# A change to a kernel

A Trainium2 kernel in raw Bass. Each change is traced through the code before it is run; then its result is given, and at the end why.

## The inputs

The reference program's inputs, by name, type and shape:

~~~text
L0_attn_hidden_states: float32 [8, 512, 512]
L0_attn_w_qkv: float32 [1536, 512]
L0_attn_w_o: float32 [512, 512]
L0_ffn_gate_W_packed: int32 [4096, 256]
L0_ffn_gate_scales: float32 [4096, 16]
L0_ffn_up_W_packed: int32 [4096, 256]
L0_ffn_up_scales: float32 [4096, 16]
L0_ffn_down_W_packed: int32 [512, 2048]
L0_ffn_down_scales: float32 [512, 128]
~~~

## The kernel

This version passes the check below. Parts that the changes do not touch are left out, as marked.

~~~python
import concourse.bass as bass
from concourse import mybir
F32 = mybir.dt.float32
F32R = mybir.dt.float32r
I32 = mybir.dt.int32
F16 = mybir.dt.float16
ALU = mybir.AluOpType
ACT = mybir.ActivationFunctionType
P = 128
BATCH, SEQ, HID = 8, 512, 512
HEADS = 16
HD = HID // HEADS
# ... lines 13 to 15 left out
KC = HID // P
TT = SEQ // P
GROUPS = HEADS // 4
TOK = BATCH * SEQ
MASKED = -1e30
PCOL = [0, 128, 384, 768]
TCOL = [0, 512, 896, 1280]
# ... lines 23 to 26 left out
class Plan:
    def __init__(self, nc):
        self.nc, self.at, self.where = nc, (nc.sbuf_base + 63) // 64 * 64, {}
    def __call__(self, name, shape, dtype, over=None, skip=0):
# ... lines 31 to 33 left out
        offset = self.where[over] + skip if over else self.at
        if not over:
            self.at += (size + 31) // 32 * 32
        self.where[name] = offset
        return self.nc.alloc_sbuf_tensor_at(name, shape, dtype, offset=offset)
def wait_apart(eng, passed, semaphore, value):
    eng.wait_ge(semaphore, value)
    eng.sem_inc(passed, 1)
def f32(ap):
    return ap.bitcast(F32)
def attention_phase(nc, bank, xT_dram, x_dram, wqkvT, woT, tri, ident_dram, x1_dram, x1T_dram, qk_dram):
    plan = Plan(nc)
    w_h = plan("w_h", [P, KC, 3 * HID], F32R)
    w_l = plan("w_l", [P, KC, 3 * HID], F32R)
    wo_h = plan("wo_h", [P, KC, HID], F32R)
    wo_l = plan("wo_l", [P, KC, HID], F32R)
    x_h = plan("x_h", [P, KC, SEQ], F32R)
    x_l = plan("x_l", [P, KC, SEQ], F32R)
    xs = plan("xs", [P, 2, SEQ], F32)
    qk_stage = plan("qk_stage", [P, 2, SEQ], F32)
    q_st = plan("q_st", [P, 2, 4, SEQ], F32R)
    k_st = plan("k_st", [P, 2, 4, SEQ], F32R)
    v_pad = plan("v_pad", [P, TT, HEADS, P], F32R)
    probs = plan("probs", [P, 4, PW], F32)
    w_stage = plan("w_stage", [P, 2, 4 * HID], F32, over="probs")
    pT_h = plan("pT_h", [P, TW], F32R)
    pT_l = plan("pT_l", [P, TW], F32R)
    lo_part = plan("lo_part", [64, SEQ], F32)
    a_sum = plan("a_sum", [P, SEQ], F32)
    a_h = plan("a_h", [P, KC, SEQ], F32R)
    a_l = plan("a_l", [P, KC, SEQ], F32R)
    y = plan("y", [P, TT, HID], F32)
    x1_stage = plan("x1_stage", [P, 2, 2, SEQ], F32)
    mask = plan("mask", [P, SEQ], F32)
    ident = plan("ident", [P, P], F32)
    neg_max = plan("neg_max", [P, 4, TT], F32)
    row_sum = plan("row_sum", [P, 4, TT], F32)
    row_inv = plan("row_inv", [P, 4, TT], F32)
    stats = plan("stats", [P, TT, 6], F32)
    mean_var = plan("mean_var", [P, TT, 2], F32)
    var_eps = plan("var_eps", [P, TT], F32)
    neg_half = plan("neg_half", [P, TT], F32)
    newton = plan("newton", [P, TT], F32)
    rstd = plan("rstd", [P, TT], F32)
    assert plan.at <= nc.sbuf_usable_end, plan.at
    proj_bank, s_bank, t_bank, o_bank = bank[0:2], bank[2:4], bank[4:6], bank[6:8]
    sem = lambda name: nc.alloc_semaphore("a_" + name)
# ... lines 81 to 85 left out
    x_high, x_split = sem("x_high"), sem("x_split")
    proj_done, proj_high, proj_free = sem("proj_done"), sem("proj_high"), sem("proj_free")
    qk_written = sem("qk_written")
    stack_loaded = [sem("stack_loaded0"), sem("stack_loaded1")]
    s_done, s_masked = sem("s_done"), sem("s_masked")
    exp_done, inv_done, norm_done = sem("exp_done"), sem("inv_done"), sem("norm_done")
    t_done, t_high, t_free = sem("t_done"), sem("t_high"), sem("t_free")
    pv_done, o_low, o_free = sem("pv_done"), sem("o_low"), sem("o_free")
    a_high, a_split = sem("a_high"), sem("a_split")
    y_loaded, y_stat, y_agg = sem("y_loaded"), sem("y_stat"), sem("y_agg")
    var_done, pow_done, newton_step, x1_done = sem("var_done"), sem("pow_done"), sem("newton_step"), sem("x1_done")
# ... lines 97 to 103 stand in the diff
        return (b * HEADS - (lag - s), s - lag + HEADS) if prev else None
    def pair_in(b, s, cur, prev):
        if s % 2:
            return None
        if s >= LAG_PAIR:
# ... lines 109 to 130 stand in the diff
                placed.setdefault(s, []).append((kind, n, use, high))
# ... lines 132 to 137 stand in the diff
    def use_base(b, cur, prev):
        if not prev:
            return PRE
# ... lines 141 to 153 stand in the diff
        with eng.Fori(1, BATCH - 1) as b:
            body(b, True, True, True)
        body(BATCH - 1, True, True, False)
        body(BATCH, False, True, False)
    SLOTS = HEADS
    block = nc.Block()
    with block as block:
        @block.sync
        def _(sp):
            def load_x(b, c):
                if c >= 2:
                    sp.wait_ge(x_split, b * KC + (c - 1))
                sp.dma_start(xs[:, c % 2, :], xT_dram[c * P:(c + 1) * P, bass.ts(b, SEQ)]).then_inc(x_loaded[c % 2], 16)
# ... lines 167 to 173 stand in the diff
                        part = j % 2 if which == 0 else j // 2
                        src = qk_dram[c % 2, which][:, part, :].rearrange("(g p) t -> p g t", g=4)
                        sp.dma_start(f32(dst[32 * j:32 * j + 32, c % 2, :, :]), src).then_inc(stack_loaded[c % 2], 16)
            load_x(0, 0)
            load_x(0, 1)
            for c in range(KC):
                if c >= 2:
                    sp.wait_ge(w_split, 2 * (c - 1))
                sp.dma_start(w_stage[:, c % 2, 0:3 * HID], wqkvT[c * P:(c + 1) * P, :]).then_inc(w_loaded[c % 2], 16)
                sp.dma_start(w_stage[:, c % 2, 3 * HID:], woT[c * P:(c + 1) * P, :]).then_inc(w_loaded[c % 2], 16)
            load_x(0, 2)
            load_x(0, 3)
            sp.dma_start(mask[:], tri).then_inc(const_loaded, 16)
            sp.dma_start(ident[:], ident_dram).then_inc(const_loaded, 16)
# ... lines 188 to 194 stand in the diff
                    for kind, c, use, _ in todo.get(s, []):
                        if kind in "qk":
# ... lines 197 to 212 stand in the diff
                    for t in X1T_SLOTS.get(s, ()):
                        if prev:
                            wait_apart(sp, passed, t_free, x1T_use(b, t, cur) + 3)
                            tok = (b - 1) * SEQ + t * P
                            for part in range(2):
# ... lines 218 to 224 stand in the diff
                        sp.dma_start(y[:], x_dram[bass.ts(b, SEQ), :].rearrange("(t p) h -> p t h", p=P)).then_inc(y_loaded, 16)
            batches(sp, body)
            sp.wait_ge(x1_stored, BATCH * 16)
            for stored in x1T_stored:
# ... lines 229 to 255 stand in the diff
                g, st = s % 4, s // 4 % 2
                n = max(P * (k + 1), FULL_RATE)
                pe.matmul(s_bank[k % 2][:, 0:n], q_st[:, st, g, k * P:(k + 1) * P], k_st[:, st, g, 0:n],
                          start=True, stop=True).then_inc(s_done, 1)
            def transpose_probs(use, count, h, k):
                if k == 0:
                    pe.wait_ge(norm_done, count * TT + TT)
                pe.wait_ge(t_free, use + 1)
                for i in range(k, TT):
                    last = pe.transpose(t_bank[k % 2][:, (i - k) * P:(i - k + 1) * P],
                                        probs[:, h % 4, PCOL[i] + k * P:PCOL[i] + (k + 1) * P], ident[:])
                last.then_inc(t_done, 1)
            def values(use, h, k):
                pe.wait_ge(t_free, use + 3)
                n = max(SEQ - k * P, FULL_RATE)
                out = o_bank[h // 2 % 2][:, SEQ - n:SEQ]
                col = TCOL[k] + SEQ - k * P - n
                pe.matmul(out, v_pad[:, k, h, :], pT_h[:, col:col + n],
                          start=(h % 2 == 0 and k == 0), stop=False, skip_group_check=True)
                pe.matmul(out, v_pad[:, k, h, :], pT_l[:, col:col + n],
                          start=False, stop=(h % 2 == 1 and k == TT - 1), skip_group_check=True).then_inc(pv_done, 1)
            def transpose_x1(use, t):
                pe.wait_ge(t_free, use + 1)
                for c in range(KC):
                    first = c // 2 * 256 + c % 2
                    last = pe.transpose(t_bank[t % 2][:, c * P:(c + 1) * P], y[:, t, first:first + 255:2], ident[:])
                last.then_inc(t_done, 1)
# ... lines 283 to 290 stand in the diff
                for s in range(SLOTS):
                    if cur and s % 4 == 0:
                        c = s // 4
                        pe.wait_ge(stack_loaded[c % 2], b * 256 + (c // 2 + 1) * 128)
# ... lines 295 to 305 stand in the diff
                                    pe.wait_ge(o_free, b * 8 + ((s - LAG_PV) // 2 + 1))
                                else:
                                    pe.wait_ge(o_free, b * 8 - ((LAG_PV - s) // 2 - 1))
                            use = (t_use(b, s - 1, k, cur, prev) if s else
                                   t_use(b - 1, SLOTS - 1, k, True, not isinstance(b, int) or b > 1))
                            values(use, v_head[1], k)
                        if t_head:
                            transpose_probs(t_use(b, s, k, cur, prev), *t_head, k)
                    if s == 9 and prev:
                        pe.wait_ge(x1_done, b * TT)
# ... lines 316 to 327 stand in the diff
            def copy(out, in_):
                return act.activation(out, in_, ACT.Copy)
            def x_part(b, c):
                act.wait_ge(x_loaded[c % 2], b * 32 + (c // 2 * 16 + 16))
                copy(x_h[:, c, :], xs[:, c % 2, :]).then_inc(x_high, 1)
            def project_high(nth, parity, kind, n, sent):
                act.wait_ge(proj_done, nth + 1)
                if kind in "qk":
                    act.wait_ge(qk_written, sent * 16)
                    copy(qk_stage[:, 0, :].bitcast(F32R), proj_bank[parity][:, :]).then_inc(proj_high, 1)
                else:
                    first = HEADS // 2 if kind == "v_second" else 0
                    v = proj_bank[parity][:, 0:HID // 2].rearrange("p (g e d) -> p e g d", e=2, d=HD)
                    dst = v_pad[:, n, first:first + HEADS // 2, :].rearrange("p (g e) n -> p e g n", e=2)
                    copy(dst[:, 0, :, 0:HD], v[:, 0, :, :])
                    copy(dst[:, 1, :, HD:2 * HD], v[:, 1, :, :]).then_inc(proj_high, 1)
            x_part(0, 0)
            x_part(0, 1)
            for c in range(KC):
                act.wait_ge(w_loaded[c % 2], 32 * (c // 2 + 1))
                copy(w_h[:, c, :], w_stage[:, c % 2, 0:3 * HID]).then_inc(w_high, 1)
                copy(wo_h[:, c, :], w_stage[:, c % 2, 3 * HID:]).then_inc(w_high, 1)
            x_part(0, 2)
            x_part(0, 3)
            act.wait_ge(zeroed, 1)
            for i, (kind, c) in enumerate((("q", 0), ("k", 0), ("q", 1), ("k", 1))):
                project_high(2 * i, 0, kind, c, i)
                project_high(2 * i + 1, 1, "v_first", i, None)
            def body(b, cur, prev, nxt):
                base, todo = use_base(b, cur, prev), projections(cur, prev, nxt)
                sent = b * 8 + 4
                for s in range(SLOTS):
                    e_head, t_head = head_in(b, s, LAG_EXP, cur, prev), head_in(b, s, LAG_T, cur, prev)
                    v_head, pair = head_in(b, s, LAG_PV, cur, prev), pair_in(b, s, cur, prev)
                    for k in range(TT):
                        if e_head:
                            count, h = e_head
                            n = P * (k + 1)
                            act.wait_ge(s_masked, count * TT + (k + 3))
# ... lines 367 to 369 left out
                        if t_head:
                            n = SEQ - k * P
                            act.wait_ge(t_done, t_use(b, s, k, cur, prev) + 1)
                            if v_head:
                                act.wait_ge(pv_done, v_head[0] * TT + (k + 1))
                            copy(pT_h[:, TCOL[k]:TCOL[k] + n], t_bank[k % 2][:, 0:n]).then_inc(t_high, 1)
                        if k == 0 and pair:
                            count, p = pair
# ... lines 378 to 383 stand in the diff
                            act.wait_ge(x1T_stored[t % 2], b * 64 - (64 - t // 2 * 32 - STORED_CREDIT))
                            copy(x1_stage[:, t % 2, 0, :].bitcast(F32R), t_bank[t % 2][:, :]).then_inc(t_high, 1)
                    group = group_in(b, s, cur, prev)
                    if group:
# ... lines 388 to 407 stand in the diff
            def low(out, whole, high):
                return dve.tensor_tensor(out, whole, high, ALU.subtract)
            dve.sem_inc(proj_free, CREDIT)
            dve.sem_inc(t_free, CREDIT)
            dve.sem_inc(s_masked, CREDIT)
            dve.sem_inc(o_free, CREDIT)
            for n in x1T_stored:
                dve.sem_inc(n, STORED_CREDIT)
            dve.memset(neg_half[:], -0.5)
            def x_part(b, c):
                dve.wait_ge(x_high, b * KC + (c + 1))
                low(x_l[:, c, :], xs[:, c % 2, :], f32(x_h[:, c, :])).then_inc(x_split, 1)
            x_part(0, 0)
            x_part(0, 1)
            for c in range(KC):
                dve.wait_ge(w_high, 2 * c + 1)
                low(w_l[:, c, :], w_stage[:, c % 2, 0:3 * HID], f32(w_h[:, c, :])).then_inc(w_split, 1)
                dve.wait_ge(w_high, 2 * c + 2)
                low(wo_l[:, c, :], w_stage[:, c % 2, 3 * HID:], f32(wo_h[:, c, :])).then_inc(w_split, 1)
            x_part(0, 2)
            x_part(0, 3)
            def project_low(high, parity, kind, n):
                dve.wait_ge(proj_high, high + 1)
                if kind in "qk":
                    low(qk_stage[:, 1, :].bitcast(F32R), proj_bank[parity][:, :], qk_stage[:, 0, :]).then_inc(proj_free, 1)
                else:
                    first = HEADS // 2 if kind == "v_second" else 0
                    v = proj_bank[parity][:, 0:HID // 2].rearrange("p (g e d) -> p e g d", e=2, d=HD)
                    dst = v_pad[:, n, first:first + HEADS // 2, :].rearrange("p (g e) n -> p e g n", e=2)
                    low(dst[:, 0, :, 64:64 + HD], v[:, 0, :, :], f32(dst[:, 0, :, 0:HD]))
                    low(dst[:, 1, :, 64 + HD:P], v[:, 1, :, :], f32(dst[:, 1, :, HD:2 * HD])).then_inc(proj_free, 1)
            for i, (kind, c) in enumerate((("q", 0), ("k", 0), ("q", 1), ("k", 1))):
                project_low(2 * i, 0, kind, c)
                project_low(2 * i + 1, 1, "v_first", i)
            dve.wait_ge(const_loaded, 32)
            def add_residual(b, use, parity, t):
                if t == 0:
                    dve.wait_ge(y_loaded, b * 16)
                dve.wait_ge(proj_done, use + 1)
                dve.tensor_tensor(y[:, t, :], proj_bank[parity][:, :], y[:, t, :], ALU.add).then_inc(proj_free, 1)
                dve.wait_ge(proj_free, use + 3)
                dve.bn_stats(stats[:, t, :], y[:, t, :]).then_inc(y_stat, 1)
                wait_apart(dve, passed, y_stat, b * TT - (TT - 1 - t))
                dve.bn_aggr(mean_var[:, t, :], stats[:, t, :]).then_inc(y_agg, 1)
            def body(b, cur, prev, nxt):
                base, todo = use_base(b, cur, prev), projections(cur, prev, nxt)
                for s in range(SLOTS):
                    n_head, t_head = head_in(b, s, LAG_NORM, cur, prev), head_in(b, s, LAG_T, cur, prev)
                    pair, group = pair_in(b, s, cur, prev), group_in(b, s, cur, prev)
                    if n_head:
                        count, h = n_head
                        dve.wait_ge(exp_done, count * TT + TT)
                        dve.reciprocal(row_inv[:, h % 4, :], row_sum[:, h % 4, :]).then_inc(inv_done, 1)
                    for k in range(TT):
                        if cur:
                            n = P * (k + 1)
                            if k == 0 and (s >= 4 or prev):
                                before = (t_use(b, s - 1, TT, cur, prev) if s else
                                          t_use(b - 1, SLOTS - 1, TT, True, not isinstance(b, int) or b > 1))
                                dve.wait_ge(t_done, before)
                            wait_apart(dve, passed, s_done, (b * HEADS + s) * TT + (k + 1))
                            dve.tensor_tensor_reduce(
                                probs[:, s % 4, PCOL[k]:PCOL[k] + n], s_bank[k % 2][:, 0:n], mask[:, SEQ - n:SEQ],
                                -SCALE, 3.0e38, ALU.add, ALU.min, neg_max[:, s % 4, k:k + 1]).then_inc(s_masked, 1)
                        if t_head:
                            n = SEQ - k * P
                            dve.wait_ge(t_high, t_use(b, s, k, cur, prev) + 1)
                            low(pT_l[:, TCOL[k]:TCOL[k] + n], t_bank[k % 2][:, 0:n],
                                f32(pT_h[:, TCOL[k]:TCOL[k] + n])).then_inc(t_free, 1)
                        if k == 0 and pair:
# ... lines 478 to 487 stand in the diff
                            low(x1_stage[:, t % 2, 1, :].bitcast(F32R), t_bank[t % 2][:, :],
                                x1_stage[:, t % 2, 0, :]).then_inc(t_free, 1)
                    if group:
# ... lines 491 to 507 stand in the diff
                        dve.scalar_tensor_tensor(newton[:, :], newton[:, :], -0.5, rstd[:, :], ALU.mult,
                                                 ALU.mult).then_inc(newton_step, 1)
                        dve.wait_ge(newton_step, b * 3 - 1)
                        dve.scalar_tensor_tensor(rstd[:, :], newton[:, :], 1.5, rstd[:, :], ALU.add,
                                                 ALU.mult).then_inc(newton_step, 1)
                        dve.wait_ge(newton_step, b * 3)
                        for t in range(TT):
                            dve.tensor_scalar(y[:, t, :], y[:, t, :], mean_var[:, t, 0:1], rstd[:, t:t + 1],
                                              ALU.subtract, ALU.mult).then_inc(x1_done, 1)
            batches(dve, body)
        @block.gpsimd
        def _(pool):
            pool.memset(f32(pT_h[:]), 0.0)
            pool.memset(f32(pT_l[:]), 0.0)
            pool.memset(f32(v_pad[:]), 0.0).then_inc(zeroed, 1)
# ... lines 523 to 528 stand in the diff
                        for k in range(TT):
# ... lines 530 to 538 stand in the diff
NS = TOK // SUPER
ST = SUPER // TILE
SUB = TILE // P
GW = 256
NG = MLP // GW
STEPS = NG * ST
UNITS = 3
BLOCK = 32
C1, C2 = 0.7978845608028654, 0.044715
def feed_forward_phase(nc, bank, x1_dram, x1T_dram, packed, scales, out_dram):
    plan = Plan(nc)
    x_h = plan("bx_h", [P, KC, SUPER], F32R)
    x_l = plan("bx_l", [P, KC, SUPER], F32R)
    acc = plan("acc", [P, SUPER // P, HID], F32)
    wg = [plan(f"wg_{n}", [P, 2, KC, GW], F32R) for n in "hl"]
    wu = [plan(f"wu_{n}", [P, 2, KC, GW], F32R) for n in "hl"]
    wd = [plan(f"wd_{n}", [P, 2, 2, HID], F32R) for n in "hl"]
# ... lines 556 to 564 left out
    var_eps = plan("bvar_eps", [P, SUPER // P], F32)
    std = plan("bstd", [P, SUPER // P], F32)
    rstd = plan("brstd", [P, SUPER // P], F32)
    neg_mean = plan("neg_mean", [P, SUPER // P], F32)
    assert plan.at <= nc.sbuf_usable_end, plan.at
    g_bank, u_bank, d_bank = bank[0:2], bank[2:4], bank[4:8]
    sem = lambda name: nc.alloc_semaphore("b_" + name)
# ... lines 572 to 582 left out
    var_done, std_done, rstd_done = sem("var_done"), sem("std_done"), sem("rstd_done")
    out_made = sem("out_made")
    passed = sem("passed")
# ... lines 586 to 603 left out
    def weight_part(part, u, w, n):
        if u == 2:
            return wd[part][:, w, n, :]
        return (wg, wu)[u][part][:, w, n:KC:2, :]
# ... lines 608 to 610 left out
    with block as block:
        @block.sync
        def _(sp):
            def load_x(st, t):
                sp.wait_ge(u_done, st * (2 * STEPS) + (2 * t + 2))
                for part, dst in enumerate((x_h, x_l)):
                    src = x1T_dram[part].rearrange("(c p) t -> p c t", p=P)[:, :, bass.ds(st * SUPER + t * TILE, TILE)]
                    sp.dma_start(f32(dst[:, :, t * TILE:(t + 1) * TILE]), src).then_inc(x_loaded[t], 16)
            def load_acc(st, t):
                sp.wait_ge(out_stored[t], st * 16 + OUT_CREDIT)
                src = x1_dram[bass.ds(st * SUPER + t * TILE, TILE), :].rearrange("(a p) h -> p a h", p=P)
                sp.dma_start(acc[:, t * SUB:(t + 1) * SUB, :], src).then_inc(acc_loaded[t], 16)
            def load_unit(number, group, u, parity):
                sp.wait_ge(w_made, number * 2 + 2)
                loaded = unit_loaded[parity]
                if u < 2:
                    cols = bass.ts(group, GW)
                    sp.dma_start(half(codes[:, parity, :], u),
                                 packed[u][:, cols].rearrange("(c p) n -> p c n", p=P)).then_inc(loaded, 16)
                    for c in range(2):
                        src = scales[u][c * 8:(c + 1) * 8, cols].unsqueeze(1).broadcast_to([8, 16, GW])
                        sp.dma_start(scale[:, parity, c * GW:(c + 1) * GW], src).then_inc(loaded, 16)
                else:
                    sp.dma_start(codes[:, parity, :], packed[2][bass.ts(group, P), :]).then_inc(loaded, 16)
                    src = scales[2][bass.ts(group, 8), :].unsqueeze(1).broadcast_to([8, 16, HID])
                    sp.dma_start(scale[:, parity, :], src).then_inc(loaded, 32)
            for u in range(UNITS):
                load_unit(u, 0, u, u % 2)
            def body(st, group, pairs, all_steps, j, first):
                if first and j == 0:
                    for t in range(ST):
                        load_x(st, t)
# ... lines 643 to 646 left out
            def tail(st):
                for t in range(ST):
                    sp.wait_ge(out_made, st * (SUPER // P) + (t + 1) * SUB)
                    dst = out_dram[bass.ds(st * SUPER + t * TILE, TILE), :].rearrange("(a p) h -> p a h", p=P)
                    sp.dma_start(dst, acc[:, t * SUB:(t + 1) * SUB, :]).then_inc(out_stored[t], 16)
            steps(sp, tail, body)
            for t in range(ST):
                sp.wait_ge(out_stored[t], NS * 16 + OUT_CREDIT)
        @block.tensor
        def _(pe):
            def three(out, a, b, c, count, at, bt):
                pe.matmul(out, at(a[0]), bt(b[0]), start=(c == 0), stop=False)
                pe.matmul(out, at(a[0]), bt(b[1]), start=False, stop=False)
                return pe.matmul(out, at(a[1]), bt(b[0]), start=False, stop=(c == count - 1))
            def gate_up(step, w, t):
                for m in range(2):
                    pe.wait_ge(hid_done, step * 2 + (m + 1))
                    for weights, out, done in ((wg, g_bank[m], g_done), (wu, u_bank[m], u_done)):
                        for c in range(KC):
                            last = three(out[:, :], weights, (x_h, x_l), c, KC,
                                         lambda x: x[:, w, c, m * P:(m + 1) * P],
                                         lambda x: x[:, c, t * TILE:(t + 1) * TILE])
                        last.then_inc(done, 1)
            def down(step, w, parity):
                pe.wait_ge(inter_split, step * 2 + (2 + SPLIT_CREDIT))
                for q in range(SUB):
                    pe.wait_ge(d_added, step * SUB + (q + 1))
                    for m in range(2):
                        last = three(d_bank[q][:, :], inter, wd, m, 2,
                                     lambda x: x[:, parity, m, q * P:(q + 1) * P],
                                     lambda x: x[:, w, m, :])
                    last.then_inc(d_done, 1)
            def body(st, group, pairs, all_steps, j, first):
                g, t = j // ST, j % ST
                if first and g == 0:
# ... lines 682 to 685 left out
                if not (first and j == 0):
# ... lines 687 to 693 left out
        def _(act):
# ... lines 695 to 700 left out
            def body(st, group, pairs, all_steps, j, first):
                for m in range(2):
                    use = (all_steps + j) * 2 + m
                    h = hid[:, m, :]
                    act.wait_ge(g_done, use + 1)
                    act.wait_ge(inter_split, use + 1)
                    act.activation(h, g_bank[m][:, :], ACT.Square, scale=C2 ** 0.5).then_inc(square_done, 1)
                    act.wait_ge(poly_done, use + 1)
# ... lines 709 to 711 left out
                    act.wait_ge(hid_done, use + (1 + HID_CREDIT))
# ... lines 713 to 718 left out
            def tail(st):
                act.wait_ge(var_done, st + 1)
                act.activation(std[:, :], var_eps[:, :], ACT.Sqrt).then_inc(std_done, 1)
            steps(act, tail, body)
        @block.vector
        def _(dve):
# ... lines 725 to 733 left out
            def unpack(number, loads, u, parity):
                step = number * 5
                dve.wait_ge(unit_loaded[parity], loads * 48)
                dve.wait_ge(w_made, number * 2 + W_CREDIT)
                raw = codes[:, parity, :]
# ... lines 739 to 752 left out
                for n in range(2):
                    dve.wait_ge(w_split, number * 2 + (n + 1))
                    dve.scalar_tensor_tensor(w32[:, n, :], value[:, n, :], 2.0 ** 14, scale[:, parity, :],
# ... lines 756 to 762 left out
            def body(st, group, pairs, all_steps, j, first):
                for m in range(2):
                    use = (all_steps + j) * 2 + m
                    h = hid[:, m, :]
                    dve.wait_ge(square_done, use + 1)
                    dve.scalar_tensor_tensor(h, h, 1.0, g_bank[m][:, :], ALU.add, ALU.mult).then_inc(poly_done, 1)
                    for q in (2 * m, 2 * m + 1):
                        if not (first and j < 2):
                            if first and j < 6 and q == 0:
                                dve.wait_ge(acc_loaded[j - 2], st * 16 + 16)
                            add_down(all_steps + (j - 2), (j - 2) % ST, q)
                    dve.wait_ge(tanh_done, use + 1)
                    dve.scalar_tensor_tensor(h, h, 1.0, g_bank[m][:, :], ALU.add, ALU.mult).then_inc(gelu_done, 1)
                    dve.wait_ge(u_done, use + (1 + U_CREDIT))
                    dve.wait_ge(gelu_done, use + 1)
# ... lines 778 to 782 left out
            def tail(st):
# ... lines 784 to 790 left out
                for a in range(n):
                    wait_apart(dve, passed, stat_done, st * n + (a + 1))
                    dve.bn_aggr(mean_var[:, a, :], stats[:, a, :]).then_inc(agg_done, 1)
                dve.wait_ge(agg_done, st * n + n)
                dve.tensor_scalar(var_eps[:, :], mean_var[:, :, 1], EPS, None, ALU.add).then_inc(var_done, 1)
                dve.tensor_scalar(neg_mean[:, :], mean_var[:, :, 0], -1.0, None, ALU.mult)
                dve.wait_ge(std_done, st + 1)
                dve.reciprocal(rstd[:, :], std[:, :]).then_inc(rstd_done, 1)
            steps(dve, tail, body)
        @block.gpsimd
        def _(pool):
            def weight_low(number, u, w):
                for n in range(2):
                    pool.wait_ge(w_high, number * 2 + (n + 1))
                    pool.tensor_tensor(weight_part(1, u, w, n), half(w32[:, n, :], u),
                                       f32(weight_part(0, u, w, n)), ALU.subtract).then_inc(w_split, 1)
            for u in range(UNITS):
                weight_low(u, u, 0)
            def body(st, group, pairs, all_steps, j, first):
                for m in range(2):
                    pool.wait_ge(inter_high, (all_steps + j) * 2 + (m + 1))
                    pool.tensor_tensor(inter[1][:, j % 2, m, :], hid[:, m, :],
                                       f32(inter[0][:, j % 2, m, :]), ALU.subtract).then_inc(inter_split, 1)
# ... lines 814 to 816 left out
            def tail(st):
                wait_apart(pool, passed, rstd_done, st + 1)
                for a in range(SUPER // P):
                    pool.tensor_scalar(acc[:, a, :], acc[:, a, :], neg_mean[:, a:a + 1], rstd[:, a:a + 1],
                                       ALU.add, ALU.mult).then_inc(out_made, 1)
            steps(pool, tail, body)
def program(nc, a, out):
    def internal(name, shape):
        return nc.dram_tensor(name, shape, F32, kind="Internal").ap()
    x1_dram = internal("x1_scratch", [TOK, HID])
    x1T_dram = internal("x1T_scratch", [2, HID, TOK])
    qk_dram = internal("qk_scratch", [2, 2, P, 2, SEQ])
    bank = [nc.alloc_psum_tensor(f"bank{i}", [P, 512], F32) for i in range(8)]
# ... lines 830 to 833 left out
def kernel(L0_attn_hidden_states, L0_attn_w_qkv, L0_attn_w_o, L0_ffn_gate_W_packed, L0_ffn_gate_scales,
# ... lines 835 to 841 left out
    x = np.ascontiguousarray(np.asarray(L0_attn_hidden_states).reshape(TOK, HID))
    causal = np.zeros((P, SEQ), np.float32)
    causal[:, SEQ - P:][np.triu_indices(P, 1)] = MASKED
# ... lines 845 to 860 left out
    out = nc.dram_tensor("out", [TOK, HID], F32, kind="ExternalOutput").ap()
    program(nc, aps, out)
    result = run_bass_kernel_spmd(nc, [arrays], core_ids=[0])
    return result.results[0]["out"].reshape(BATCH, SEQ, HID)
~~~

## The check

Each version is built for the chip and then run in the instruction-level simulator with its race detector on. The run must end, and the outputs must be finite and agree with the reference within bounds. A version can fail by a data race, a semaphore race, a deadlock, NaN or inf, wrong values, a read of memory that it has not written, or a refusal by the build. The simulator fills memory that was never written with NaN and refuses most reads of bytes that still belong to an earlier tile.

## Change 1, to the kernel above

~~~diff
--- before.py
+++ after.py
@@ -97,7 +97,7 @@
     x1_stored = sem("x1_stored")
     x1T_stored = [sem("x1T_stored0"), sem("x1T_stored1")]
     passed = sem("passed")
-    LAG_EXP, LAG_NORM, LAG_T, LAG_PV, LAG_PAIR = 1, 2, 3, 4, 6
+    LAG_EXP, LAG_NORM, LAG_T, LAG_PV, LAG_PAIR, LAG_SPLIT = 1, 2, 3, 4, 6, 9
     def head_in(b, s, lag, cur, prev):
         if s >= lag:
             return (b * HEADS + (s - lag), s - lag) if cur and s - lag < HEADS else None
@@ -109,22 +109,24 @@
             return (b * 8 + (s - LAG_PAIR) // 2, (s - LAG_PAIR) // 2) if cur else None
         return (b * 8 - (LAG_PAIR - s) // 2, 8 - (LAG_PAIR - s) // 2) if prev else None
     def group_in(b, s, cur, prev):
-        if s % 4:
+        if s % 4 != 1:
             return None
-        if s >= 8:
-            return (b * GROUPS + (s - 8) // 4, (s - 8) // 4) if cur else None
-        return (b * GROUPS - (8 - s) // 4, GROUPS - (8 - s) // 4) if prev else None
+        if s >= LAG_SPLIT:
+            return (b * GROUPS + (s - LAG_SPLIT) // 4, (s - LAG_SPLIT) // 4) if cur else None
+        return (b * GROUPS - (LAG_SPLIT - s) // 4, GROUPS - (LAG_SPLIT - s) // 4) if prev else None
+    OUT_SLOT = 6
+    NEXT_SLOT = OUT_SLOT + TT
     def projections(cur, prev, nxt):
         plan_ = {}
         if cur:
             plan_ = {0: [("q", 2)], 1: [("k", 2)], 2: [("q", 3)], 3: [("k", 3)],
-                     4: [("v_second", 0), ("v_second", 1)], 5: [("v_second", 2)], 6: [("v_second", 3)]}
+                     4: [("v_second", 0), ("v_second", 1)], 5: [("v_second", 2), ("v_second", 3)]}
         if prev:
-            for s, t in ((5, 0), (6, 1), (7, 2), (7, 3)):
-                plan_.setdefault(s, []).append(("out", t))
+            for t in range(TT):
+                plan_[OUT_SLOT + t] = [("out", t)]
         if nxt:
-            for i, (kind, c) in enumerate((("q", 0), ("k", 0), ("q", 1), ("k", 1))):
-                plan_[12 + i] = [(kind, c), ("v_first", i)]
+            plan_.update({10: [("q", 0)], 11: [("k", 0)], 12: [("q", 1)], 13: [("k", 1)],
+                          14: [("v_first", 0), ("v_first", 1)], 15: [("v_first", 2), ("v_first", 3)]})
         placed, use, high = {}, 0, 0
         for s in sorted(plan_):
             for kind, n in plan_[s]:
@@ -132,6 +134,8 @@
                 use += 1
                 high += kind != "out"
         return placed
+    def split_after(todo, s, k):
+        return [work for i, work in enumerate(todo.get(s, ())) if (i + 1) * TT // len(todo[s]) == k + 1]
     def uses_before(slot, cur, prev, nxt):
         return sum(len(v) for s, v in projections(cur, prev, nxt).items() if s < slot)
     PRE = 8
@@ -141,13 +145,14 @@
         return b * 20 + 4 if cur else BATCH * 20 + 4 - 8
     def high_base(b):
         return b * 16 + PRE
-    X1T_SLOTS = {9: (0, 1), 10: (2, 3)}
+    NORM_SLOT = 10
+    X1T_SLOTS = {11: (0, 1), 12: (2, 3)}
     def t_use(b, s, k, cur, prev):
         if not prev:
             return (s - LAG_T) * TT + k
-        return b * 68 - 16 + s * TT + k + (4 if s > 10 else 2 if s > 9 else 0)
+        return b * 68 - 16 + s * TT + k + (4 if s > 12 else 2 if s > 11 else 0)
     def x1T_use(b, t, cur):
-        return b * 68 - 16 + ((40, 41, 46, 47)[t] if cur else 12 + t)
+        return b * 68 - 16 + ((48, 49, 54, 55)[t] if cur else 12 + t)
     CREDIT = 2
     def batches(eng, body):
         body(0, True, False, True)
@@ -167,7 +172,7 @@
             def write_qk(use, which, c):
                 sp.wait_ge(proj_free, use + 3)
                 sp.dma_start(qk_dram[c % 2, which], qk_stage[:]).then_inc(qk_written, 16)
-            def read_stacks(n, c, written):
+            def read_stacks(c, written):
                 wait_apart(sp, passed, qk_written, written * 16)
                 for which, dst in enumerate((q_st, k_st)):
                     for j in range(4):
@@ -188,7 +193,7 @@
             for i, (kind, c) in enumerate((("q", 0), ("k", 0), ("q", 1), ("k", 1))):
                 write_qk(2 * i, "qk".index(kind), c)
                 if kind == "k":
-                    read_stacks(1, c, 2 * c + 2)
+                    read_stacks(c, 2 * c + 2)
             def body(b, cur, prev, nxt):
                 base, todo = use_base(b, cur, prev), projections(cur, prev, nxt)
                 for s in range(SLOTS):
@@ -197,16 +202,13 @@
                             if kind == "q":
                                 wait_apart(sp, passed, stack_loaded[c % 2], b * 256 + (128 if c >= 2 else 256))
                             write_qk(base + use, "qk".index(kind), c)
-                    if s in (3, 7) and cur:
+                    if s % 4 == 3 and (cur if s < 8 else nxt):
                         wait_apart(sp, passed, s_done, (b * HEADS + s + 1) * TT)
-                        read_stacks(None, s // 4 + 2, b * 8 + (6 if s == 3 else 8))
-                    if s in (13, 15) and nxt:
-                        wait_apart(sp, passed, s_done, (b * HEADS + (12 if s == 13 else 16)) * TT)
-                        read_stacks(None, (s - 13) // 2, b * 8 + (10 if s == 13 else 12))
-                    if s == 8 and nxt:
-                        for k in range(KC):
-                            load_x(b + 1, k)
-                    if s == 9 and prev:
+                        read_stacks((s // 4 + 2) % 4, b * 8 + (6 + s // 4 * 2))
+                    if OUT_SLOT <= s + 1 < NEXT_SLOT and nxt:
+                        for c in (0, 1) if s + 1 == OUT_SLOT else (s + 2 - OUT_SLOT,) if s + 2 < NEXT_SLOT else ():
+                            load_x(b + 1, c)
+                    if s == NORM_SLOT + 1 and prev:
                         wait_apart(sp, passed, x1_done, b * TT)
                         sp.dma_start(x1_dram[bass.ts(b - 1, SEQ), :].rearrange("(t p) h -> p t h", p=P),
                                      y[:]).then_inc(x1_stored, 16)
@@ -218,7 +220,7 @@
                                 sp.dma_start(
                                     x1T_dram[part].rearrange("(c p) t -> p c t", p=P)[:, :, bass.ds(tok, P)],
                                     x1_stage[:, t % 2, part, :].rearrange("p (c t) -> p c t", c=KC)).then_inc(x1T_stored[t % 2], 16)
-                    if s == 11 and cur:
+                    if s == 13 and cur:
                         if prev:
                             wait_apart(sp, passed, t_done, x1T_use(b, 3, cur) + 1)
                             wait_apart(sp, passed, x1_stored, b * 16)
@@ -229,27 +231,27 @@
                 sp.wait_ge(stored, BATCH * TT // 2 * 32 + STORED_CREDIT)
         @block.tensor
         def _(pe):
-            def three(out, ah, al, bh, bl, at, bt):
-                for c in range(KC):
-                    pe.matmul(out, at(ah, c), bt(bh, c), start=(c == 0), stop=False)
-                    pe.matmul(out, at(ah, c), bt(bl, c), start=False, stop=False)
-                    last = pe.matmul(out, at(al, c), bt(bh, c), start=False, stop=(c == KC - 1))
-                return last
-            def project(use, parity, kind, n):
-                pe.wait_ge(proj_free, use + 1)
-                out = proj_bank[parity]
+            def project(use, parity, kind, n, c):
+                if c == 0:
+                    pe.wait_ge(proj_free, use + 1)
                 if kind in "qk":
-                    col = "qk".index(kind) * HID + n * P
-                    last = three(out[:, :], w_h, w_l, x_h, x_l, lambda w, k: w[:, k, col:col + P],
-                                 lambda x, k: x[:, k, :])
+                    out, left, right = proj_bank[parity][:, :], (w_h, w_l), (x_h, x_l)
+                    cols = slice(0, SEQ)
+                    first = "qk".index(kind) * HID + n * P
+                    rows = slice(first, first + P)
                 elif kind == "out":
-                    last = three(out[:, :], a_h, a_l, wo_h, wo_l, lambda a, k: a[:, k, n * P:(n + 1) * P],
-                                 lambda w, k: w[:, k, :])
+                    out, left, right = proj_bank[parity][:, :], (a_h, a_l), (wo_h, wo_l)
+                    rows, cols = slice(n * P, (n + 1) * P), slice(0, HID)
                 else:
-                    col = 2 * HID + (HID // 2 if kind == "v_second" else 0)
-                    last = three(out[:, 0:HID // 2], x_h, x_l, w_h, w_l, lambda x, k: x[:, k, n * P:(n + 1) * P],
-                                 lambda w, k: w[:, k, col:col + HID // 2])
-                last.then_inc(proj_done, 1)
+                    out, left, right = proj_bank[parity][:, 0:HID // 2], (x_h, x_l), (w_h, w_l)
+                    first = 2 * HID + (HID // 2 if kind == "v_second" else 0)
+                    rows, cols = slice(n * P, (n + 1) * P), slice(first, first + HID // 2)
+                passes = ((0, 0), (0, 1), (1, 0))
+                for i, (l, r) in enumerate(passes):
+                    last = pe.matmul(out, left[l][:, c, rows], right[r][:, c, cols],
+                                     start=(c == 0 and i == 0), stop=(c == KC - 1 and i == 2))
+                if c == KC - 1:
+                    last.then_inc(proj_done, 1)
             def scores(b, s, k):
                 use = (b * HEADS + s) * TT + k
                 pe.wait_ge(s_masked, use + 1)
@@ -283,8 +285,10 @@
             pe.wait_ge(w_split, 2 * KC)
             pe.wait_ge(x_split, KC)
             for i, (kind, c) in enumerate((("q", 0), ("k", 0), ("q", 1), ("k", 1))):
-                project(2 * i, 0, kind, c)
-                project(2 * i + 1, 1, "v_first", i)
+                for j in range(KC):
+                    project(2 * i, 0, kind, c, j)
+                for j in range(KC):
+                    project(2 * i + 1, 1, "v_first", i, j)
             pe.wait_ge(const_loaded, 32)
             def body(b, cur, prev, nxt):
                 base, todo = use_base(b, cur, prev), projections(cur, prev, nxt)
@@ -295,11 +299,18 @@
                     if cur and s == 4:
                         pe.wait_ge(proj_free, base + 2)
                     if cur and s == 12:
-                        pe.wait_ge(proj_free, base + uses_before(8, cur, prev, nxt) + 2)
+                        pe.wait_ge(proj_free, base + uses_before(OUT_SLOT, cur, prev, nxt) + 2)
+                    if s == OUT_SLOT and prev:
+                        pe.wait_ge(a_split, b * GROUPS)
+                    if s == NEXT_SLOT and nxt:
+                        pe.wait_ge(x_split, b * KC + 2 * KC)
+                    pieces = [(kind, n, use, c) for kind, n, use, _ in todo.get(s, []) for c in range(KC)]
                     t_head, v_head = head_in(b, s, LAG_T, cur, prev), head_in(b, s, LAG_PV, cur, prev)
                     for k in range(TT):
                         if cur:
                             scores(b, s, k)
+                        for kind, n, use, c in pieces[k * len(pieces) // TT:(k + 1) * len(pieces) // TT]:
+                            project(base + use, use % 2, kind, n, c)
                         if v_head:
                             if v_head[1] % 2 == 0 and k == 0:
                                 if s >= LAG_PV:
@@ -316,12 +327,6 @@
                     for t in X1T_SLOTS.get(s, ()):
                         if prev:
                             transpose_x1(x1T_use(b, t, cur), t)
-                    if s == 12 and nxt:
-                        pe.wait_ge(x_split, b * KC + 2 * KC)
-                    if s == 5 and prev:
-                        pe.wait_ge(a_split, b * GROUPS)
-                    for kind, n, use, _ in todo.get(s, []):
-                        project(base + use, use % 2, kind, n)
             batches(pe, body)
         @block.scalar
         def _(act):
@@ -378,6 +383,18 @@
                             act.wait_ge(pv_done, count * (2 * TT) + 2 * TT)
                             act.wait_ge(o_free, count + 2)
                             copy(lo_part[:, :], o_bank[p % 2][64:P, :]).then_inc(o_low, 1)
+                        if k == 1 and OUT_SLOT <= s < NEXT_SLOT and nxt:
+                            if s == OUT_SLOT:
+                                act.wait_ge(proj_done, base + uses_before(OUT_SLOT, cur, prev, nxt))
+                            x_part(b + 1, s - OUT_SLOT)
+                        for kind, n, use, _ in split_after(todo, s, k):
+                            if kind == "v_second" and n == 0 and prev:
+                                act.wait_ge(pv_done, b * (HEADS * TT))
+                            if kind == "v_first" and n == 0:
+                                act.wait_ge(pv_done, (b * HEADS + 8) * TT)
+                            if kind != "out":
+                                project_high(base + use, use % 2, kind, n, sent)
+                                sent = sent + (kind in "qk")
                     for t in X1T_SLOTS.get(s, ()):
                         if prev:
                             act.wait_ge(t_done, x1T_use(b, t, cur) + 1)
@@ -388,20 +405,8 @@
                         count, c = group
                         act.wait_ge(o_free, count * 2 + 4)
                         if c == 0 and prev:
-                            act.wait_ge(proj_done, base + uses_before(8, cur, prev, nxt))
+                            act.wait_ge(proj_done, base + uses_before(NEXT_SLOT, cur, prev, nxt))
                         copy(a_h[:, c, :], a_sum[:, :]).then_inc(a_high, 1)
-                    if s == 8 and nxt:
-                        act.wait_ge(proj_done, base + uses_before(8, cur, prev, nxt))
-                    if 8 <= s < 12 and nxt:
-                        x_part(b + 1, s - 8)
-                    if s == 4 and cur and prev:
-                        act.wait_ge(pv_done, b * (HEADS * TT))
-                    if s == 12 and nxt:
-                        act.wait_ge(pv_done, (b * HEADS + 8) * TT)
-                    for kind, n, use, _ in todo.get(s, []):
-                        if kind != "out":
-                            project_high(base + use, use % 2, kind, n, sent)
-                            sent = sent + (kind in "qk")
             batches(act, body)
         @block.vector
         def _(dve):
@@ -478,10 +483,15 @@
                             count, p = pair
                             dve.wait_ge(o_low, count + 1)
                             if p % 2 == 0 and (p or prev):
-                                dve.wait_ge(a_high, (b * GROUPS + p // 2) if s >= LAG_PAIR else (b * GROUPS - (GROUPS - p // 2)))
+                                dve.wait_ge(a_split, (b * GROUPS + p // 2) if s >= LAG_PAIR else (b * GROUPS - (GROUPS - p // 2)))
                             r = 64 * (p % 2)
                             dve.tensor_tensor(a_sum[r:r + 64, :], o_bank[p % 2][0:64, :], lo_part[:, :],
                                               ALU.add).then_inc(o_free, 1)
+                        for kind, n, use, high in split_after(todo, s, k):
+                            if kind == "out":
+                                add_residual(b, base + use, use % 2, n)
+                            else:
+                                project_low(high_base(b) + high, use % 2, kind, n)
                     for t in X1T_SLOTS.get(s, ()):
                         if prev:
                             dve.wait_ge(t_high, x1T_use(b, t, cur) + 1)
@@ -491,17 +501,10 @@
                         count, c = group
                         dve.wait_ge(a_high, count + 1)
                         low(a_l[:, c, :], a_sum[:, :], f32(a_h[:, c, :])).then_inc(a_split, 1)
-                    if 8 <= s < 12 and nxt:
-                        x_part(b + 1, s - 8)
-                    for kind, n, use, high in todo.get(s, []):
-                        if kind == "out":
-                            add_residual(b, base + use, use % 2, n)
-                        else:
-                            project_low(high_base(b) + high, use % 2, kind, n)
-                    if s == 7 and prev:
+                    if s == NEXT_SLOT - 1 and prev:
                         dve.wait_ge(y_agg, b * TT)
                         dve.tensor_scalar(var_eps[:, :], mean_var[:, :, 1], EPS, None, ALU.add).then_inc(var_done, 1)
-                    if s == 8 and prev:
+                    if s == NORM_SLOT and prev:
                         dve.wait_ge(pow_done, b)
                         dve.tensor_tensor(newton[:, :], var_eps[:, :], rstd[:, :], ALU.mult).then_inc(newton_step, 1)
                         dve.wait_ge(newton_step, b * 3 - 2)
@@ -523,6 +526,9 @@
             def body(b, cur, prev, nxt):
                 for s in range(SLOTS):
                     head = head_in(b, s, LAG_NORM, cur, prev)
+                    if s == NORM_SLOT and prev:
+                        pool.wait_ge(var_done, b)
+                        pool.tensor_tensor(rstd[:, :], var_eps[:, :], neg_half[:, :], ALU.pow).then_inc(pow_done, 1)
                     if head:
                         count, h = head
                         wait_apart(pool, passed, inv_done, count + 1)
@@ -530,9 +536,11 @@
                             p = probs[:, h % 4, PCOL[k]:PCOL[k] + P * (k + 1)]
                             pool.tensor_scalar(p, p, row_inv[:, h % 4, k:k + 1], 1.0, ALU.mult,
                                                ALU.mult).then_inc(norm_done, 1)
-                    if s == 8 and prev:
-                        pool.wait_ge(var_done, b)
-                        pool.tensor_tensor(rstd[:, :], var_eps[:, :], neg_half[:, :], ALU.pow).then_inc(pow_done, 1)
+                    if OUT_SLOT <= s < NEXT_SLOT and nxt:
+                        c = s - OUT_SLOT
+                        pool.wait_ge(x_high, (b + 1) * KC + (c + 1))
+                        pool.tensor_tensor(x_l[:, c, :], xs[:, c % 2, :], f32(x_h[:, c, :]),
+                                           ALU.subtract).then_inc(x_split, 1)
             batches(pool, body)
 TILE = 512
 SUPER = 2048
~~~

### Trace

1. The diff, hunk by hunk.
- Constants: `LAG_SPLIT = 9`; `group_in` moves from slots s%4==0 to s%4==1; `projections` is re-placed (out at slots 6..9, next batch at 10..15); `split_after` is added; `NORM_SLOT = 10`, `X1T_SLOTS = {11, 12}`, `t_use` and `x1T_use` are renumbered.
- Sync: `read_stacks` at s = 3, 7, 11, 15; `load_x(b + 1, ·)` at s = 5, 6, 7; x1 store at 11; y load at 13.
- Tensor: `project` takes one chunk `c`; pieces are spread over k; the `a_split` and `x_split` waits move.
- Scalar: `x_part` at s = 6..9, k = 1; `project_high` goes inside the k loop; the a_h guard uses `uses_before(NEXT_SLOT)`.
- Vector: projection work goes inside the k loop; the a_sum guard becomes `a_split`; var_eps at slot 9; Newton steps and normalisation at slot 10.
- GpSimd: pow moves to the start of slot 10; it now writes `x_l` and increments `x_split`.

2. Use numbers. `uses_before(6)` = 4 + 2 + 2 = 8, and `uses_before(10)` = 12. A middle batch has 8 + 4 + 8 = 20 uses. Batch 0 has 16 on top of PRE 8, so batch 1 starts at 24 = 1*20+4. The counts agree. There are 16 high uses per batch, which matches `high_base`.

3. t uses. Batch 0 transposes at slots 3..15, 52 uses, and batch 1 starts at 68-16 = 52. Slots 0..11 take 48, so x1 tiles 0 and 1 take 48 and 49. Slot 12 takes 50..53, x1 tiles 2 and 3 take 54 and 55, and slot 13 starts at 56 = 52+4. This matches `(48, 49, 54, 55)`. The last body has slots 0..2, 12 uses, then 12+t. Closed.

4. Does `split_after` match the pieces? With two items there are 8 pieces, two per k. Item 0 ends at k = 1 and item 1 at k = 3; `(i + 1) * TT // 2` gives 2 and 4, so k = 1 and 3. With one item it gives 4, so k = 3. Slot 5, use 6, needs use 4 freed, which happens at slot 4, k = 1. Use 7 needs use 5, freed at slot 4, k = 3. No cycle.

5. Can `load_x(b + 1, 0)` at s = 5 overwrite `xs` still being read? It has no wait of its own. PE waited `x_split` for every chunk of batch b before its q0 projection (for batch 0, `pe.wait_ge(x_split, KC)`). That leads through proj_done, proj_high and proj_free to `sp.wait_ge(proj_free, use + 3)` in `write_qk`, earlier on sync. Chunk 2 waits `x_split >= (b+1)*4+1`, which GpSimd gives at slot 6; chunk 3 waits for +2 at slot 7. Closed.

6. Is `x_h`/`x_l` overwritten under `v_second`? The scalar queue waits `proj_done >= base + 8` at slot 6, covering slots 0..5. GpSimd follows through `x_high >= (b+1)*KC + c + 1`. The subtract has SBUF operands only, so the Trainium skill's PSUM page, which bars GpSimd from PSUM, does not object. The vector engine's four prologue increments of `x_split` precede GpSimd's through PE's wait, proj_done and x_high.

7. Stacks. At s = 11, chunk 0 overwrites stack 0, last used by scores 8..11, and `s_done >= (b*16+12)*4` covers them. `qk_written` reaches b*8+10 with k0, also in slot 11. At s = 15, chunk 1 needs b*8+12, written by slot 13. The q0 write needs `stack_loaded[0] >= b*256+256`, issued at s = 3. Closed.

8. a_sum. Group c runs at slot 9+4c after pair 2c+1 at slot 8+4c. Pair 2 at slot 10 waits `a_split >= b*4+1`, incremented by the vector engine at slot 9. Pair 0 at slot 6 needs b*4, reached at slot 5. The out projection waits `a_split >= b*4` at slot 6. `a_h` chunk 0 waits for 12 uses at the end of slot 9, which PE reaches at slot 9, k = 3. Closed.

9. v_pad. `v_second` at slot 4 waits `pv_done >= b*64`; head 15 of the previous batch ends at slot 3. `v_first` at slot 14 waits for heads 0..7, and head 7 ends at slot 11. Closed.

10. The normalisation chain. Out tiles reach y at slots 6..9. The vector engine sends `var_done` at the end of slot 9, and GpSimd does pow at the start of slot 10. The vector engine waits `pow_done >= b` under `if s == NORM_SLOT and prev:`, after its slot-10 k loop, and only in that block does `ALU.subtract, ALU.mult).then_inc(x1_done, 1)` run. So `x1_done` reaches b*4 only after the vector engine's slot 10.

11. Who waits for `x1_done`? Sync does, at `NORM_SLOT + 1` = 11, which is consistent. PE does too:
`if s == 9 and prev:`
`pe.wait_ge(x1_done, b * TT)`
These lines stand between PE's k loop and its x1 transposes. The PE hunks cover old lines 295-305 and then 316 onward, so these lines lie in neither and survive with the literal 9. Before the change the normalisation was at slot 8, ahead of this wait.

12. Does this close a cycle? Take b = 1, the first trip with prev. After slot 9's k loop PE waits `x1_done >= 4`. No earlier batch increments it, because batch 0 has prev False, so its value is 0. The vector engine finishes slot 9: the scores of slot 9 are issued, out tile 3 is projected at k = 3, and `a_high` arrives. It enters slot 10 with cur True, and at k = 0 runs `wait_apart(dve, passed, s_done, (b * HEADS + s) * TT + (k + 1))` = (16+10)*4+1 = 105. PE has issued scores through slot 9 only, so `s_done` is at most (16+10)*4 = 104. The 105th increment comes from `scores(1, 10, 0)`, behind PE's blocked wait. The normalisation lies behind the vector engine's wait.

13. Could anything else release either side? Only the tensor queue increments `s_done`, and only the slot-10 block increments `x1_done`. The Trainium skill's TensorE page allows LDWEIGHTS to be pulled ahead of in-flight matmuls but keeps matmuls in program order, so the slot-10 score cannot run ahead of the wait. GpSimd may finish pow, since `var_done` arrives, but that does not move the vector engine past `s_done`. The cycle PE → vector → PE holds on every schedule.

14. Remaining places. The y load at s = 13 waits for `x1_stored` and the t_done of use 54+1, and is never reached at b = 1. `x1_stage` is reached only at slot 11. The interleaved projection and score groups use different banks (`bank[0:2]` against `bank[2:4]`), so one `start` does not clear the other's written bits. Omitted lines need not be guessed at for the cycle.

15. Weighing. The buffer hand-overs and renumberings traced in steps 2 to 9 close, and no ordering fault was found in batch 0 or in the first slots of batch 1. The stale PE wait at slot 9, for a normalisation that moved to slot 10, blocks batch 1 with certainty: PE needs 4 on `x1_done` while the vector engine needs 105 on `s_done`. The forecast is a deadlock.

Verdict before the run: it deadlocks (chance of passing: 2 in 100).

### Result

The version deadlocked.

~~~text
DeadlockException: Deadlock detected!
simulate(): machine quiescent with 5 timeline(s) still parked — deadlock:
  Core 0: DVE waits for PE, PE waits for DVE.
  The program has branches, so an instruction said to be still to come may never run.
  Core 0: DVE is stuck at I-6428 (EventSemaphore, just before kernel.py:474): a_s_done (Sem116) is 104 and must be >= 105. PE I-1356 (Matmult, kernel.py:260) adds 1 on each pass of its loop, and PE is stuck in that loop at I-2136; 127 more instructions would add to it.
  Core 0: PE is stuck at I-2136 (RegisterAlu, just before kernel.py:260): a_x1_done (Sem135) is 0 and must be >= 4. DVE I-6483 (TensorScalarPtr, kernel.py:518) would add 1, but comes 33 instructions after I-6428, where DVE is stuck; 11 more instructions would add to it.
  Core 0: SP is stuck at I-321 (DMACopy, kernel.py:174): a_proj_free (Sem112) is 38 and must be >= 39. DVE I-5921 (TensorTensor, kernel.py:414) adds 1 on each pass of its loop, and DVE is stuck in that loop at I-6428; 35 more instructions would add to it.
  Core 0: PL is stuck at I-7525 (EventSemaphore, just before kernel.py:537): a_inv_done (Sem119) is 25 and must be >= 26. DVE I-5864 (Reciprocal, kernel.py:465) adds 1 on each pass of its loop, and DVE is stuck in that loop at I-6428; 33 more instructions would add to it.
  Core 0: ACT is stuck at I-4581 (RegisterAlu, just before kernel.py:334): a_t_done (Sem121) is 92 and must be >= 93. PE I-1394 (Matmult, kernel.py:267) adds 1 on each pass of its loop, and PE is stuck in that loop at I-2136; 151 more instructions would add to it.
~~~

## Trying a fix

Steps 11 and 12 found it: PE holds at slot 9 with `a_x1_done` 0 against 4, DVE at slot 10 with `a_s_done` 104 against 105. The literal 9 must follow the normalisation to `NORM_SLOT + 1`, still ahead of the first `transpose_x1`. Sync's matching wait already moved.

~~~diff
--- before.py
+++ after.py
@@ -323,5 +323,5 @@
                         if t_head:
                             transpose_probs(t_use(b, s, k, cur, prev), *t_head, k)
-                    if s == 9 and prev:
+                    if s == NORM_SLOT + 1 and prev:
                         pe.wait_ge(x1_done, b * TT)
                     for t in X1T_SLOTS.get(s, ()):
~~~

PE now issues the scores of slots 10 and 11 before waiting, so DVE can finish slot 10 and raise `x1_done`. The wait still precedes the reads of `y` at slot 11, and no count changes. The run stopped in batch 1, so a hidden race or hold in later slots is the remaining risk, chiefly around `x1T_stored`, the slot-12 transposes and the interleaved projections. The printed counts for these close, which favours a pass. Chance of passing: 86 in 100.

The patched version passed the check.

The pass confirms that the wait at `NORM_SLOT + 1` lets every batch finish, and it reports no race in the later slots that the forecast feared; the patched version was not run on a chip. It cures the fault: the same wait still guards `transpose_x1`, and no other order is added. Nothing of the change is given up, and the printed code shows no other stale slot to mend. The word "must" above is too strict about the place: by the code, the end of PE's slot 10 also stands after the slot-10 scores and before the first `transpose_x1`, though that version was not run.

## Why change 1 failed

The deciding rule comes from the code: each queue meets its waits in order, so a wait must not stand ahead of work that its producer needs first. Before the change the normalisation at slot 8 needed only scores that PE issued ahead of its slot-9 wait. The Trainium skill's TensorE page keeps matmuls in program order, and its hang page names unsatisfiable semaphore waits as a cause, so a chip would hang too (not run).

The trace in hindsight. Steps 10 to 13 decided it, and they hold.

Step 14's "the t_done of use 54+1" is right only if it means use 55. Read as use 54 with the wait's own + 1, it is one too low: `x1T_use(b, 3, cur) + 1` takes the entry 55, so in batch 1 the wait value is 52+55+1 = 108. The forecast does not depend on it.

The result bears out part of the recounting: `proj_free` at 38 is 24+12+2, and `t_done` at 92 is 52+40. PL's wait for `inv_done` 26 belongs to slot 11, so it had issued the pow, as step 13 allowed. The pass of the patched version leaves the hand-overs of steps 5 to 9 with no reported fault.

To carry over. When a producer block moves to a later slot of a software-pipelined loop, find every wait on its semaphore in the other queues, including literal slot numbers in lines outside the diff. Check that each such wait still comes after whatever that queue must issue for the producer to reach its new place.
